# A change to a kernel

A Trainium2 kernel in raw Bass. Each change is traced through the code before it is run; then its result is given, and at the end why.

## The inputs

From the reference program:

~~~python
kernel_name = 'mk_adaln_attn_ffn_d1_seqx_r8_0cfcb1'
~~~

The reference program's inputs, by name, type and shape:

~~~text
x: float32 [8, 128, 128]
cond_1024: float32 [8, 128]
L0_cond_Wx: float32 [128, 128]
L0_cond_Wh: float32 [128, 128]
L0_cond_b: float32 [128]
L0_attn_latent_w: float32 [128, 36]
L0_attn_latent_b: float32 [36]
L0_attn_Wd_w: float32 [16, 128, 36]
L0_attn_Wd_b: float32 [16, 36]
L0_attn_out_w: float32 [576, 128]
L0_attn_out_b: float32 [128]
L0_cond2_conv_b: float32 [128]
L0_cond2_Wp: float32 [128, 128]
L0_cond2_bp: float32 [128]
L0_cond2_Ws: float32 [128, 64]
L0_cond2_bs: float32 [64]
L0_cond2_A_log: float32 [64]
L0_cond2_dt_log: float32 [64]
L0_cond2_Wo: float32 [64, 128]
L0_cond2_bo: float32 [128]
L0_ffn_Wqkv: float32 [6, 128, 3072]
L0_ffn_q_scale: float32 [6, 64]
L0_ffn_k_scale: float32 [6, 64]
L0_ffn_Wo: float32 [6, 1024, 128]
L0_ffn_ln_g: float32 [6, 128]
L0_ffn_ln_b: float32 [6, 128]
L0_ffn_W1: float32 [6, 128, 682]
L0_ffn_b1: float32 [6, 682]
L0_ffn_W2: float32 [6, 341, 128]
L0_ffn_b2: float32 [6, 128]
~~~

## The kernel

This version passes the check below. Parts that the changes do not touch are left out, as marked.

~~~python
from contextlib import ExitStack
import concourse.bass as bass
import numpy as np
from concourse import mybir
ALU = mybir.AluOpType
ACT = mybir.ActivationFunctionType
AX_X = mybir.AxisListType.X
F32 = mybir.dt.float32
BF16 = mybir.dt.bfloat16
F32R = mybir.dt.float32r
I32 = mybir.dt.int32
P = 128
NB = 8
T = 128
D = 128
MASKED = -1e30
AH, AL = 16, 36
ODD = 64
SN = 64
HT_AT = 3
DEPTH, FH, FD, WIN = 6, 16, 64, 32
# ... lines 22 to 37 left out
SUM_BANKS_X = REST_BANKS_H
REST_BANKS_X = MINUS_BANKS_H
OWN_BANKS = (6, 7)
# ... lines 41 to 46 stand in the diff
    inv_freq = (1.0 / 10000.0 ** (half / FD)).astype(np.float32)
    t = np.arange(T, dtype=np.float32)
    freqs = t[:, None] * inv_freq[None, :]
    base = ((half + 0.4 * FD) / (1.4 * FD)).astype(np.float32)
    power = (t - T // 2) / np.float32(WIN // 2)
    scale = (base[None, :] ** power[:, None]).astype(np.float32)
    cos, sin = np.cos(freqs), np.sin(freqs)
    rot = [np.concatenate(a, 1) for a in (
        (SCORE_SCALE * cos * scale, SCORE_SCALE * cos * scale), (SCORE_SCALE * sin * scale, -SCORE_SCALE * sin * scale),
        (cos / scale, cos / scale), (sin / scale, -sin / scale))]
# ... lines 57 to 60 left out
    return {
        "rope": np.stack(rot, 1).astype(np.float32),
        "eye": np.eye(P, dtype=np.float32),
# ... lines 64 to 71 left out
def heads_of(tile, n, d=FD):
    return tile.rearrange("p (h d) -> p h d", d=d)
def program(nc, A, out):
    ctx = ExitStack()
    with ctx:
# ... lines 77 to 80 left out
        bank = ctx.enter_context(nc.psum_tensor("bank", [P, 8, BANK], F32))
        eye = sb("eye", [P, P])
# ... lines 83 to 107 left out
        wo2 = sb("wo2", [SN, D])
        bo2 = sb("bo2", [P, D])
# ... lines 110 to 122 left out
        X = sb("X", [P, NB, D])
# ... lines 124 to 135 left out
        v_tok = sb("v_tok", [P, 2, FH, FD])
        kvT = sb("kvT", [ODD + AL, 2, T])
        kv = sb("kv", [P, 2, ODD])
# ... lines 139 to 145 stand in the diff
        decay = sb("decay", [SN, NB, T])
        small = sb("small", [SN, 8])
        bpc = sb("bpc", [D, 1])
        xs = sb("xs", [P, 2, D])
        xsT = sb("xsT", [D, 2, T])
# ... lines 151 to 227 left out
        in_gate = sem("in_gate")
# ... lines 229 to 294 left out
        g_proj = sem("g_proj")
        g_pre = sem("g_pre")
        g_v = sem("g_v")
        g_a = sem("g_a")
        g_out = sem("g_out")
        g_y = sem("g_y")
        warm_ready = sem("warm_ready")
        xs_ready = sem("xs_ready")
        xT_ready = sem("xT_ready")
        xsT_ready = sem("xsT_ready")
        qkv_ready = sem("qkv_ready")
# ... lines 306 to 345 left out
        x_ready = sem("x_ready")
# ... lines 347 to 360 left out
        def value(eng, x):
            return x if isinstance(x, int) else eng.snap(x)
        def place(eng, unit):
            return value(eng, unit % NB), value(eng, unit // NB), value(eng, (unit // NB) % 2)
        def one(tile, n):
            return tile[:, n] if isinstance(n, int) else tile[:, bass.ds(n, 1)].rearrange(
                "p a n -> p (a n)")
        def column(name):
            return A[name].rearrange("(p a) -> p a", a=1)
        def over_rows(ap, n):
            return ap.rearrange("(a n) -> a n", a=1).to_broadcast([P, n])
        @block.sync
        def _(sp):
            sp.dma_start(x_tok[:], A["x"].rearrange("b t c -> t b c")).then_inc(in_x, 16)
            sp.dma_start(eye[:], A["eye"]).then_inc(in_x, 16)
# ... lines 376 to 379 left out
            sp.dma_start(rnn_b[:], column("L0_cond_b")).then_inc(in_rnn, 16)
# ... lines 381 to 387 left out
            sp.dma_start(conv_b[:], column("L0_cond2_conv_b")).then_inc(in_const, 16)
            sp.dma_start(bp[:], column("L0_cond2_bp")).then_inc(in_const, 16)
            sp.wait_ge(pool_up, 1)
            for at in (0, ODD):
                sp.dma_start(latw[:, at:at + AL], A["L0_attn_latent_w"]).then_inc(in_att, 16)
                sp.dma_start(latb[at:at + AL, :], column("L0_attn_latent_b")).then_inc(in_att, 16)
# ... lines 394 to 399 left out
                             A["L0_attn_out_w"].rearrange("(k o l) c -> o l k c", o=2, l=AL)[at // ODD]).then_inc(in_att, 16)
            sp.dma_start(outb[:], over_rows(A["L0_attn_out_b"], D)).then_inc(in_att, 16)
            sp.dma_start(ws[:], A["L0_cond2_Ws"]).then_inc(in_gate, 16)
# ... lines 403 to 410 stand in the diff
                def row(name):
                    return A[name][bass.ds(layer, 1)]
                for dst, src in (
# ... lines 414 to 416 left out
                    (b1[:, half], row("L0_ffn_b1").to_broadcast([P, 2 * FI])),
                    (w2[:, half, 0:2], row("L0_ffn_W2")[:, 0:256].rearrange("a (k p) c -> p (a k) c", p=P)),
                    (w2[0:FI - 256, half, 2], row("L0_ffn_W2")[:, 256:FI].rearrange("a p c -> p (a c)")),
                    (b2[:, half], row("L0_ffn_b2").to_broadcast([P, D])),
                ):
                    sp.dma_start(dst, src).then_inc(in_w, 16)
            def send_diagonals_x(step, slot):
                for d in range(2):
                    src = x_part[d][:, step, :] if isinstance(step, int) else x_part[d][:, bass.ds(step, 1), :].rearrange(
                        "p a n -> p (a n)")
                    dst = bass.AP(ring.tensor, (slot * P * 2 + d) * NB * D, [[2 * NB * D + 1, P], [D, NB], [1, 1]])
                    sp.dma_start(dst, src.unsqueeze(2), allow_slow_non_contiguous=True).then_inc(diag_x_sent, 16)
            def bring_diagonals_x(slot, half):
                rows = slice(4 * half, 4 * half + 4)
                sp.dma_start(diag[1][:, :, rows, :].bitcast(F32), ring[slot][:, :, rows, :]).then_inc(diag_x_ready[half], 16)
# ... lines 432 to 451 left out
            with sp.Fori(0, T // RING) as turn:
                for u in range(RING):
                    t = RING * turn + u
# ... lines 455 to 466 left out
            for layer in range(2, DEPTH):
                sp.wait_ge(in_w, LAYER_LOADS * layer)
                sp.wait_ge(x_ready, NB * layer)
# ... lines 470 to 474 left out
        def _(pool):
# ... lines 476 to 510 left out
            pool.memset(decay[:], 1.0).then_inc(pool_up, 1)
# ... lines 512 to 520 left out
            def triangle(n, src, half, done):
                rows = slice(4 * half, 4 * half + 4)
                pool.tensor_tensor(tri[n][:, rows, :], upto[:].unsqueeze(1).to_broadcast([P, 4, D]),
                                   src[:, rows].unsqueeze(2).to_broadcast([P, 4, D]), ALU.mult).then_inc(done, 1)
            def place_sums_x(half, count):
                rows = slice(4 * half, 4 * half + 4)
# ... lines 527 to 530 left out
                pool.tensor_scalar(adds[:, rows, 0:D - 1, 2], src[:, :, 0:D - 1], -1.0, OFFSET, ALU.mult, ALU.add).then_inc(
                    sum_placed_x, 1)
            def diagonal(n, d, half, values, done):
                rows = slice(4 * half, 4 * half + 4)
                pool.tensor_tensor(diag[n][:, d, rows, :], eye[:].unsqueeze(1).to_broadcast([P, 4, D]),
                                   values.unsqueeze(2).to_broadcast([P, 4, D]), ALU.mult).then_inc(done, 1)
# ... lines 537 to 539 left out
            pool.tensor_scalar(minus_eye, eye[:], -1.0, None, ALU.mult).then_inc(rnn_const, 1)
# ... lines 541 to 566 left out
            pool.tensor_tensor(x_tok[:], x_tok[:], outb[:].unsqueeze(1).to_broadcast([P, NB, D]),
                               ALU.add).then_inc(pool_up, 1)
            def keep(i, par, new, mid, old, ahead):
                if mid:
                    pool.wait_ge(a_x1, value(pool, i))
                    pool.tensor_copy(one(X1, value(pool, i - 1)), x1s[:, 1 - par, :]).then_inc(a_kept, 1)
            slots(pool, NB, 3, keep)
            def slot(i, par, new, score, mid, old, ahead):
                def link(ins, semaphore, count):
                    ins.then_inc(semaphore, 1)
                    pool.wait_ge(semaphore, count)
                i = value(pool, i)
                def rotated(c):
# ... lines 580 to 584 left out
                    pool.tensor_tensor(o, c_, s_[:, :, ::-1, :], ALU.add).then_inc(rot_sum, 1)
# ... lines 586 to 593 left out
                def scaled(c):
                    pool.wait_ge(rot_sum, four + (c + 1))
                    pool.tensor_tensor(heads_of(qk[:, c, :], 8), heads_of(qk[:, c, :], 8),
                                       rs[:, c, :].unsqueeze(2).to_broadcast([P, 8, FD]),
                                       ALU.mult).then_inc(qk_ready, 1)
# ... lines 599 to 602 left out
                def add_bias():
                    half = place(pool, i - 2)[2]
                    pool.tensor_tensor(xmb[:, par, :], xm[:, par, :], one(b2, half), ALU.add).then_inc(xmb_ready, 1)
# ... lines 606 to 627 left out
        def _(act):
            act.wait_ge(xT_pe, 2)
            act.copy(xT[:, 0:T, 4:8].rearrange("c t b -> c b t"), heads_of(bank[:, 1, :], 4, T)).then_inc(xT_sb, 1)
            act.wait_ge(bp_pe, 1)
            act.activation(bpc[:], bank[:, 3, 0:1], ACT.Identity, bias=bp[:], scale=1.0).then_inc(bpc_ready, 1)
            def lower_h(first):
                for n in (first, first + 1):
                    ins = act.activation(diag[0][:, 1, n, :], eye[:], ACT.Copy, scale=part[:, 1, n:n + 1])
                ins.then_inc(diag_lower_h[1], 1)
            def triangle_mid():
                for n in (2, 3):
                    ins = act.activation(tri[0][:, n, :], upto[:], ACT.Copy, scale=h_now[:, n:n + 1])
                ins.then_inc(tri_h_mid, 1)
            def take_sums_x(half, count):
                sums_ = bank[:, SUM_BANKS_X[half], :]
                act.wait_ge(sum_ready[1], count)
                act.activation(guess_x[:, 4 * half:4 * half + 4, 1:], sums_.rearrange("p (n k) -> p n k", k=D),
                               ACT.Identity, bias=offset[:, 1:2], scale=1.0).then_inc(guessed, 1)
                act.activation(bank[:, REST_BANKS_X[half], :], sums_, ACT.Identity, bias=offset[:, 0:1],
                               scale=-1.0).then_inc(less_guess, 1)
            def copy_guess_h(half, count):
                act.wait_ge(sum_ready[0], count)
                act.copy(guess_h[:, 4 * half:4 * half + 4, :], bank_rows(GUESS_BANKS_H[half])).then_inc(guess_copied, 1)
            def less_guess_of_h():
                act.activation(bank[:, REST_BANKS_H[1], :], bank[:, GUESS_BANKS_H[1], :], ACT.Copy,
                               scale=-1.0).then_inc(less_guess_h, 1)
            def place_minus_h(half):
                act.activation(minus_h[half][:, :, 0:D - 1], bank_rows(GUESS_BANKS_H[half])[:, :, 0:D - 1], ACT.Copy,
                               scale=-1.0).then_inc(minus_placed[half], 1)
            def place_rests_x(half, count):
                act.wait_ge(rest_ready[1], count)
                act.copy(adds[:, 4 * half:4 * half + 4, :, 0],
# ... lines 660 to 667 left out
            with act.Fori(0, T) as t:
# ... lines 669 to 686 left out
                act.wait_ge(rest_placed_x, counts[1])
                take_sums_x(0, counts[2])
                take_sums_x(1, counts[3])
# ... lines 690 to 696 stand in the diff
                def exp(n, sub):
                    act.wait_ge(a_sub, sub)
                    act.activation(prob[:, 1024 * n:1024 * n + 1024], prob[:, 1024 * n:1024 * n + 1024], ACT.Exp,
                                   scale=float(D // AH) ** -0.5).then_inc(a_exp, 1)
                def probs(c):
                    act.wait_ge(a_pT, four + (c - 3))
                    act.copy(probT[:, 4 * c:4 * c + 4, :], heads_of(bank[:, 4 + c % 2, :], 4, T)).then_inc(a_pTe, 1)
                if new:
                    act.wait_ge(a_kv, i + 1)
                    act.activation(kvT[:, par, :], bank[0:ODD + AL, 7, 0:T], ACT.Identity, bias=latb[:],
                                   scale=1.0).then_inc(a_kvT, 1)
                if mid:
                    exp(1, two)
# ... lines 710 to 721 stand in the diff
                    act.activation(one(gate_u, b), bank[0:SN, 0, T:2 * T], ACT.Identity, bias=bs[:], scale=1.0)
                    act.activation(one(gate_c, b), bank[SN:2 * SN, 0, 0:T], ACT.Tanh, bias=bpc[SN:2 * SN, :],
                                   scale=1.0).then_inc(g_pre, 1)
# ... lines 725 to 729 left out
                if mid:
                    for c in (0, 1):
                        act.wait_ge(a_pv, two + (c - 1))
                        act.copy(attT[:, 4 * c:4 * c + 4, :], heads_of(bank[:, 6 + c, :], 4, T)).then_inc(a_zTe, 1)
# ... lines 734 to 752 stand in the diff
                two = value(act, 2 * i)
                def square(c):
                    act.wait_ge(qkv_ready, value(act, 6 * i) + (c + 1))
# ... lines 756 to 758 left out
                def values(c):
# ... lines 760 to 762 left out
                    act.copy(v_tok[:, par, 8 * c:8 * c + 8, :], heads_of(bank[:, c, :], 8)).then_inc(v_ready, 1)
                def probs(c):
                    act.wait_ge(pT_ready[c % 2], two + (c // 2 - 3))
                    act.copy(probT[:, 4 * c:4 * c + 4, :], heads_of(bank[:, 4 + c % 2, :], 4, T)).then_inc(
                        pT_copied[c % 2], 1)
                def turned(c):
# ... lines 769 to 771 left out
                    act.copy(dst[:, h:h + 4, :], heads_of(bank[:, 4 + c % 2, :], 4, T)).then_inc(qkT_copied[c % 2], 1)
                def exp_of_rows():
                    act.wait_ge(s_sub, i)
                    act.activation(prob[:, 0:1024], prob[:, 0:1024], ACT.Exp).then_inc(s_exp[0], 1)
                def exp_of_heads():
                    act.wait_ge(s_less, i)
                    for h in range(8):
                        at = (h % 4) * T
                        ins = act.activation(prob[:, 1024 + h * T:1024 + (h + 1) * T], bank[:, 2 + h // 4, at:at + T],
                                             ACT.Exp, bias=less_mx[:, 1, h:h + 1], scale=1.0,
                                             accum_out=den[:, 1, h:h + 1])
                    ins.then_inc(s_exp[1], 1)
                def attended(c):
                    act.wait_ge(attT_ready[c], i - 1)
                    act.copy(attT[:, 4 * c:4 * c + 4, :], heads_of(bank[:, 4 + c, :], 4, T)).then_inc(attT_copied[c], 1)
                def normed():
                    layer = place(act, i - 3)[1]
                    act.wait_ge(xnT_ready, i - 2)
                    act.activation(xnT[:], bank[:, 6, 0:T], ACT.Identity, scale=ln_g[:, bass.ds(layer, 1)],
                                   bias=ln_b[:, bass.ds(layer, 1)]).then_inc(xnT_copied, 1)
# ... lines 792 to 797 left out
                def hidden():
                    act.wait_ge(hgT_ready, i - 2)
                    act.copy(hgT[:, 0:2, :], heads_of(bank[:, 7, 0:2 * T], 2, T))
                    act.copy(hgT[0:FI - 256, 2, :], bank[0:FI - 256, 7, 2 * T:3 * T]).then_inc(hgT_copied, 1)
# ... lines 802 to 827 left out
                table(ACT.Exp, 2)
# ... lines 829 to 832 left out
                if ahead:
                    bring(i + 1, 1 - par)
# ... lines 835 to 840 left out
                if ahead:
                    shifted(i + 1, 1 - par)
                if score:
# ... lines 844 to 851 stand in the diff
        @block.vector
        def _(dve):
            dve.memset(ones_row[:], 1.0).then_inc(ones_ready, 1)
            dve.memset(o_fin[:], 0.0).then_inc(zeros_ready, 1)
            dve.wait_ge(xT_pe, 1)
            dve.tensor_copy(xT[:, 0:T, 0:4].rearrange("c t b -> c b t"), heads_of(bank[:, 0, :], 4, T)).then_inc(xT_sb, 1)
# ... lines 858 to 867 left out
            for link in (2, 3):
                dve.memset(fix_keep[:, :, :, link:10:3], 1.0)
# ... lines 870 to 882 left out
            def open_step(this):
                dve.wait_ge(h_made, this)
                if not isinstance(this, int):
                    dve.wait_ge(h_ready, value(dve, this - 1))
                dve.tensor_copy(h_now[:], h_own).then_inc(h_static, 1)
                dve.tensor_tensor(tri[0][:, 0:2, :], upto[:].unsqueeze(1).to_broadcast([P, 2, D]),
                                  h_own[:, 0:2].unsqueeze(2).to_broadcast([P, 2, D]), ALU.mult).then_inc(tri_h_first, 1)
# ... lines 890 to 892 left out
            def difference_h(half, count):
                rows = slice(4 * half, 4 * half + 4)
                dst = bank_rows(REST_BANKS_H[half])
                dve.wait_ge(guess_copied, count)
                dve.tensor_scalar(dst[:, :, 0:1], guess_h[:, rows, 0:1], -1.0, None, ALU.mult)
                dve.tensor_tensor(dst[:, :, 1:], bank_rows(GUESS_BANKS_H[half])[:, :, 0:D - 1], guess_h[:, rows, 1:],
                                  ALU.subtract).then_inc(diff_ready, 1)
            def fold_x(half):
                rows = slice(4 * half, 4 * half + 4)
                return dve.tensor_reduce(minus_h[half][:, :, D - 1], chain[:, rows, :], AX_X, ALU.add)
            def fold_h(half):
                return dve.tensor_reduce(pre[:, 4 * half:4 * half + 4], links_h[half], mybir.AxisListType.XY, ALU.add)
# ... lines 905 to 907 left out
            def products(dst, a, b):
                return tt(dst, a.unsqueeze(3).to_broadcast([P, a.shape[1], 2, 2]),
                          b.unsqueeze(2).to_broadcast([P, a.shape[1], 2, 2]), ALU.mult)
            def tanh():
# ... lines 912 to 956 left out
                n_g = tt(links[:, :, :, 1:3], high.rearrange("p n a k -> p (n a) k").unsqueeze(3).to_broadcast([P, 3 * NB, 3, 2]),
                         signs[:].unsqueeze(1).unsqueeze(1).to_broadcast([P, 3 * NB, 3, 2]), ALU.mult)
# ... lines 959 to 961 left out
                n_t = step(dve.tensor_tensor_scan(
                    fix_trace[:].rearrange("p n a k -> p (n a k)"), fix_keep.rearrange("p n a k -> p (n a k)"),
                    fix_add.rearrange("p n a k -> p (n a k)"), 0.0, ALU.mult, ALU.add))
                n_l = tt(quot_part[:, :, 1], nq, quot_part[:, :, 0], ALU.subtract)
                n_b = tt(q0_big, q0, big, ALU.mult)
                tt(q_keep[:, :, Q_TERMS - 1], rc, big, ALU.mult)
# ... lines 968 to 970 left out
                tt(q_seq[:, :, Q_TERMS - 1], q0_big, small_x, ALU.add)
                after(n_t)
                tt(q_seq[:, :, 0], clamped, fix_trace[:, :, 1, 8], ALU.mult)
                after(tt(q_seq[:, :, 5], nq, fix_trace[:, :, 2, 9], ALU.mult))
                dve.tensor_tensor_scan(
                    q_trace.rearrange("p n k -> p (n k)"), q_keep.rearrange("p n k -> p (n k)"),
                    q_seq[:].rearrange("p n k -> p (n k)"), 0.0, ALU.mult, ALU.add).then_inc(h_made, 1)
# ... lines 978 to 988 left out
            dve.tensor_copy(bias_at, rnn_b[:].to_broadcast([P, NB])).then_inc(x_split, 1)
            open_step(1)
            with dve.Fori(0, T // UNROLL) as turn:
                count[0] = 0
                dve.sem_clear(rnn_op)
                for u in range(UNROLL):
                    t = UNROLL * turn + u
# ... lines 996 to 1010 left out
            def maxima(n, ready, done_max, done_sub, count):
                scores = bank[:, 2:4, :].rearrange("p a (h t) -> p (a h) t", t=T)
                dve.wait_ge(ready, count + 1)
                dve.tensor_reduce(mx[:, n, :], scores, AX_X, ALU.max).then_inc(done_max, 1)
# ... lines 1015 to 1021 stand in the diff
                    rows = prob[:, 1024 * n:1024 * n + 1024].rearrange("p (h t) -> p h t", t=T)
                    count = two + (n - 1)
                    dve.wait_ge(a_exp, count)
                    dve.tensor_reduce(den[:, n, :], rows, AX_X, ALU.add).then_inc(a_den, 1)
# ... lines 1026 to 1028 left out
                    dve.tensor_tensor(rows, rows, rden[:, 8 * n:8 * n + 8].unsqueeze(2).to_broadcast([P, 8, T]),
                                      ALU.mult).then_inc(a_norm, 1)
                if mid:
                    normalise_latent(0)
                if new:
                    for c in (0, 1):
                        dve.wait_ge(a_q, 2 * i + (c + 1))
                        dve.tensor_tensor(qT[0:ODD + AL, 4 * c:4 * c + 4, :], heads_of(bank[0:ODD + AL, c, :], 4, T),
                                          wdb[:, 4 * c:4 * c + 4].unsqueeze(2).to_broadcast([ODD + AL, 4, T]),
                                          ALU.add).then_inc(a_qT, 1)
                if mid:
                    normalise_latent(1)
# ... lines 1041 to 1046 stand in the diff
                    if not (isinstance(i, int) and i < 3):
                        dve.wait_ge(a_kept, i - 2)
                    dve.tensor_tensor(x1s[:, 1 - par, :], bank[:, 6, 0:D], one(x_tok, j), ALU.add).then_inc(a_x1, 1)
# ... lines 1050 to 1080 stand in the diff
                    layer = place(dve, i)[1]
                def rotate(c):
                    head = heads_of(bank[:, c % 2, :], 8)
# ... lines 1084 to 1086 left out
                    for n, dst in ((0, rot_c), (1, rot_s)):
                        table = rope_l[:, bass.ds(layer, 1), 2 * (c % 2) + n, :]
                        ins = dve.tensor_tensor(heads_of(dst[:, c % 2, :], 8), head, table.to_broadcast([P, 8, FD]),
                                                ALU.mult)
                    ins.then_inc(rot_ready, 1)
                def squares(c):
                    dve.tensor_reduce(ss[:, c, :], heads_of(sq[:, c % 2, :], 8), AX_X, ALU.add).then_inc(ss_ready, 1)
# ... lines 1094 to 1099 left out
                def subtract():
                    dve.wait_ge(s_max, i)
                    dve.tensor_tensor(rows_of(0), scores, less_mx[:, 0, :].unsqueeze(2).to_broadcast([P, 8, T]),
                                      ALU.add).then_inc(s_sub, 1)
                def denominators():
                    dve.wait_ge(s_exp[0], i)
                    dve.tensor_reduce(den[:, 0, :], rows_of(0), AX_X, ALU.add).then_inc(s_den, 1)
# ... lines 1107 to 1112 left out
                def normalise(n):
                    dve.wait_ge(s_rden[n], i)
                    dve.tensor_tensor(rows_of(n), rows_of(n),
                                      rden[:, 8 * n:8 * n + 8].unsqueeze(2).to_broadcast([P, 8, T]),
                                      ALU.mult).then_inc(p_ready, 1)
                two = value(dve, 2 * i)
                if old:
                    batch_k, _, half_k = place(dve, i - 3)
                    bias = one(b1, half_k)
                    count = value(dve, 2 * i - 5)
                if mid:
                    mine = xm[:, par, :]
                def gate_bias():
                    dve.wait_ge(hg_ready, count)
                    dve.tensor_tensor(gate_in[:], bank[:, 7, 0:FI], bias[:, FI:2 * FI], ALU.add).then_inc(gate_ready, 1)
                def value_bias():
                    dve.wait_ge(hg_ready, count + 1)
                    dve.tensor_tensor(bank[:, 6, 0:FI], bank[:, 6, 0:FI], bias[:, 0:FI], ALU.add).then_inc(val_ready, 1)
                def gated():
                    dve.wait_ge(val_ready, i - 2)
                    dve.wait_ge(gelu_ready, i - 2)
                    dve.tensor_tensor(hg[:], bank[:, 6, 0:FI], gate_g[:], ALU.mult).then_inc(mul_ready, 1)
                def add_attended():
                    dve.wait_ge(o_ready, i - 1)
                    dve.tensor_tensor(mine, bank[:, 6, 0:D], one(X, place(dve, i - 2)[0]), ALU.add).then_inc(xm_ready, 1)
# ... lines 1138 to 1145 left out
                def add_hidden():
                    dve.wait_ge(y_ready, i - 2)
                    dve.wait_ge(xmb_ready, i - 2)
                    dve.tensor_tensor(one(X, batch_k), bank[:, 7, 0:D], xmb[:, 1 - par, :], ALU.add).then_inc(x_ready, 1)
                def norm():
                    dve.wait_ge(rstd_ready, i - 1)
                    dve.tensor_scalar(xn[:, 0:64], mine[:, 0:64], mv[:, 0:1], rstd[:, 1:2], ALU.subtract, ALU.mult)
                    dve.tensor_scalar(xn[:, 64:128], bank[:, 6, 0:64], mv[:, 0:1], rstd[:, 1:2], ALU.subtract,
                                      ALU.mult).then_inc(xn_ready, 1)
# ... lines 1155 to 1188 left out
                if old:
                    add_hidden()
                if mid:
# ... lines 1192 to 1197 stand in the diff
            dve.tensor_tensor(o_fin[:], X[:], X1[:], ALU.add).then_inc(fin_ready, 1)
        @block.tensor
        def _(pe):
            pe.wait_ge(in_x, 64)
            for half in range(2):
                for b in range(4):
                    ins = pe.transpose(bank[:, half, b * T:(b + 1) * T], x_tok[:, 4 * half + b, :], eye[:])
                ins.then_inc(xT_pe, 1)
            pe.transpose(bank[:, 2, 0:NB], cond[:], eye[0:NB, 0:NB]).then_inc(cond_pe, 1)
# ... lines 1207 to 1225 left out
            def rests_x(half, count, landed):
                a, b = 4 * half, 4 * half + 4
                at = bank[:, REST_BANKS_X[half], :]
                rows = at.rearrange("p (n k) -> p n k", k=D)
                pe.wait_ge(guessed, count)
                pe.wait_ge(less_guess, count)
                pe.matmul(rows, eye[:], guess_x[:, a:b, 0:D], start=False, stop=True, skip_group_check=True)
# ... lines 1233 to 1242 left out
            for bnk in REST_BANKS_X:
                ins = pe.matmul(bank[:, bnk, :], eye[:], x_tok[:, 0:4, :].rearrange("p n k -> p (n k)"), start=True, stop=True)
# ... lines 1245 to 1251 left out
            with pe.Fori(0, T) as t:
# ... lines 1253 to 1263 left out
                for half in range(2):
                    if half == 0:
                        pe.wait_ge(diff_ready, this)
                    else:
                        pe.wait_ge(guess_copied, counts[1])
                        pe.wait_ge(less_guess_h, this)
                        pe.matmul(bank_rows(REST_BANKS_H[1])[:, :, 1:], eye[:], guess_h[:, 4:8, 0:D - 1], start=False,
# ... lines 1271 to 1282 left out
            def transposed(dst, src, cols, n, done):
                for m in range(n):
                    ins = pe.transpose(dst[:, m * T:(m + 1) * T], src[:, cols + m * P:cols + (m + 1) * P], eye[:])
# ... lines 1286 to 1288 left out
            def probs_transposed(c, done):
                for m in range(4):
                    at = prob_block(4 * c + m)
                    ins = pe.transpose(bank[:, 4 + c % 2, m * T:(m + 1) * T], prob[:, at:at + P], eye[:])
# ... lines 1293 to 1296 left out
            def scores(n, q, k, width, done):
                for m in range(4):
                    for odd in (0, 1):
                        rows = slice(64 * odd, 64 * odd + width)
# ... lines 1301 to 1307 stand in the diff
                two = value(pe, 2 * i)
                def probs(c):
                    pe.wait_ge(a_norm, two + (c // 2 - 1))
                    if c >= 2:
                        pe.wait_ge(a_pTe, four + (c - 5))
                    elif old:
                        pe.wait_ge(a_pTe, four + (c - 5))
                    probs_transposed(c, a_pT)
                def all_scores(n):
# ... lines 1317 to 1320 left out
                    scores(n, qT, lambda rows, m: kvT[rows, par, :], AL, a_s)
                if new:
# ... lines 1323 to 1326 left out
                    for c in (0, 1):
                        if mid:
                            pe.wait_ge(a_qT, two + (c - 1))
                        if c == 0 and later:
                            pe.wait_ge(g_pre, i - 2)
# ... lines 1332 to 1336 left out
                    pe.transpose(bank[:, 7, T:T + ODD + AL], kvT[:, par, :], eye[0:ODD + AL, 0:ODD + AL]).then_inc(
                        a_kn, 1)
                if mid:
                    probs(0)
# ... lines 1341 to 1346 stand in the diff
                    pe.wait_ge(a_x1, i - 1)
                    pe.transpose(bank[:, 1, 0:T], x1s[:, par, :], eye[:]).then_inc(a_x1T, 1)
                    pe.wait_ge(a_x1Te, i - 1)
                    if later and not new:
                        pe.wait_ge(g_pre, i - 2)
                    for tap in range(NB):
                        pe.matmul(bank[:, 0, 0:T], conv_w[:, tap, :], x1T[:, par, tap:tap + T],
                                  start=(tap == 0), stop=(tap == NB - 1))
                    pe.matmul(bank[0:SN, 0, T:2 * T], ws[:], x1T[:, par, NB - 1:], start=True,
                              stop=True).then_inc(g_proj, 1)
                if mid:
# ... lines 1358 to 1363 left out
                    for c in (0, 1):
                        for m in range(4):
                            for odd in (0, 1):
                                ins = pe.matmul(bank[ODD * odd:ODD * odd + ODD, 6 + c, m * T:(m + 1) * T],
                                                kv[:, 1 - par, :], probT[:, 8 * c + 2 * m + odd, :], start=True, stop=True)
# ... lines 1369 to 1374 stand in the diff
                        ins = pe.matmul(bank[:, 6, 0:D], attT[:, m, :], outw[:, m, :], start=(m == 0), stop=(m == AH // 2 - 1))
                    ins.then_inc(a_o, 1)
            pe.wait_ge(in_att, IN_ATT)
            pe.wait_ge(in_gate, IN_GATE)
            pe.wait_ge(pool_up, 3)
            pe.wait_ge(h_ready, T + 1)
            pe.wait_ge(bpc_ready, 1)
            pe.wait_ge(diag_x_ready[0], 16 * T + 32)
            pe.wait_ge(diag_x_sent, 32 * (T + RING))
# ... lines 1384 to 1400 stand in the diff
                    _, layer, half = place(pe, i)
                    pe.wait_ge(in_w, LAYER_LOADS * layer + LAYER_LOADS)
                    w = one(qkv_w, half)
                    pe.wait_ge(xsT_ready, i + 1)
                def project(c):
# ... lines 1406 to 1408 left out
                    elif score:
                        pe.wait_ge(v_ready, two + (c - 1))
                    pe.matmul(bank[:, c % 2, :], xsT[:, par, :], w[:, at:at + BANK], start=True,
                              stop=True).then_inc(qkv_ready, 1)
                def probs(c):
# ... lines 1414 to 1416 left out
                    elif c < 2:
# ... lines 1418 to 1421 left out
                def turn_qk(c):
# ... lines 1423 to 1425 left out
                    elif c >= 2:
                        pe.wait_ge(qkT_copied[c % 2], two - 1)
                    elif old:
                        pe.wait_ge(attT_copied[c], i - 2)
                    transposed(bank[:, 4 + c % 2, :], qk[:, c, :], 0, 4, qkT_ready[c % 2])
                def masked(n):
                    if n == 1:
                        pe.wait_ge(s_sub, i)
                    elif mid:
                        pe.wait_ge(s_exp[1], i - 1)
                    mask(1)
                def all_scores(n):
                    for which in range(2):
                        pe.wait_ge(qkT_copied[which], two + (n - 1))
                    scores(n, qT, lambda rows, m: kT[rows, m, :], FD, s_ready)
                def values(c):
# ... lines 1442 to 1444 left out
                    for m in range(4):
                        for odd in (0, 1):
                            h = 8 * c + 2 * m + odd
                            ins = pe.matmul(bank[64 * odd:64 * odd + 64, 4 + c, m * T:(m + 1) * T], v_tok[:, par, h, :],
                                            probT[:, h, :], start=True, stop=True)
                    ins.then_inc(attT_ready[c], 1)
                def widen(c):
                    if c == 0:
                        pe.wait_ge(xnT_copied, i - 2)
                        pe.wait_ge(x_ready, i + 5)
# ... lines 1455 to 1466 left out
                def turn_normed():
                    pe.wait_ge(xn_ready, i - 2)
                    pe.transpose(bank[:, 6, 0:T], xn[:], eye[:]).then_inc(xnT_ready, 1)
# ... lines 1470 to 1475 left out
                def shift_up():
                    pe.wait_ge(xm_ready, i - 1)
                    pe.matmul(bank[:, 6, 0:64], shift[:], xm[:, par, 64:128], start=True, stop=True).then_inc(
# ... lines 1479 to 1491 left out
                if old:
                    half_k = place(pe, i - 3)[2]
                    w1_k, w2_k = one(w1, half_k), w2[:, bass.ds(half_k, 1)]
# ... lines 1495 to 1539 left out
                    attention_out()
                if new:
                    project(5)
                if mid:
# ... lines 1544 to 1551 stand in the diff
        "L0_cond2_bp", "L0_cond2_Ws", "L0_cond2_bs", "L0_cond2_A_log", "L0_cond2_dt_log", "L0_cond2_Wo",
        "L0_cond2_bo", "L0_ffn_Wqkv", "L0_ffn_q_scale", "L0_ffn_k_scale", "L0_ffn_Wo", "L0_ffn_ln_g", "L0_ffn_ln_b",
        "L0_ffn_W1", "L0_ffn_b1", "L0_ffn_W2", "L0_ffn_b2"]
_OUT = ((NB, T, D), "float32")
# ... lines 1556 to 1568 left out
~~~

## The check

Each version is built for the chip and then run in the instruction-level simulator with its race detector on. The run must end, and the outputs must be finite and agree with the reference within bounds. A version can fail by a data race, a semaphore race, a deadlock, NaN or inf, wrong values, a read of memory that it has not written, or a refusal by the build. The simulator fills memory that was never written with NaN and refuses most reads of bytes that still belong to an earlier tile. The race detector takes semaphore waits and drains, with what follows from them, as order. Queue order serves between TensorE's matmuls and transposes, except in the row-tile case below; on another engine it does not order a compute instruction's write after an earlier compute instruction's read, whatever the distance. It also counts as data races, when nothing orders them, two engines on one PSUM bank and 32-partition quadrant, reads included; two matmuls from different row tiles of one tiling mode into one bank and quadrant; and two Pool instructions in which different Q7 cores both read or both write the same 16 partitions, the cores being counted from each operand's start partition. A wait on an engine's compute instruction covers its earlier compute instructions. Most reads of SBUF or PSUM bytes last written under another tensor's name are refused, padding included.

## Change 1, to the kernel above

~~~diff
--- before.py
+++ after.py
@@ -41,6 +41,7 @@
 Q_TERMS = 7
 OFFSET = 12.0
 UNROLL = 4
+GATE_BANKS = (2, 6)
 RING = 4
 def constants():
     half = np.arange(0, FD, 2, dtype=np.float32)
@@ -139,7 +140,8 @@
         x1s = sb("x1s", [P, 2, D])
         x1T = sb("x1T", [D, 2, NB - 1 + T])
         gate_z = sb("gate_z", [SN, NB * T + 2])
-        gate_zb = gate_z[:, 0:NB * T].rearrange("p (b t) -> p b t", t=T)
+        gate_zb = gate_z[:, 2:].rearrange("p (b t) -> p b t", t=T)
+        gate_cols = [slice(0, 2 + NB // 2 * T), slice(2 + NB // 2 * T, 2 + NB * T)]
         gate_e = sb("gate_e", [SN, NB * T + 2])
         gate_c = sb("gate_c", [SN, NB, T])
         gate_u = sb("gate_u", [SN, NB, T])
@@ -403,8 +405,8 @@
             sp.dma_start(bs[:], column("L0_cond2_bs")).then_inc(in_gate, 16)
             sp.dma_start(wo2[:], A["L0_cond2_Wo"]).then_inc(in_gate, 16)
             sp.dma_start(bo2[:], over_rows(A["L0_cond2_bo"], D)).then_inc(in_gate, 16)
-            sp.dma_start(gate_z[:, NB * T:NB * T + 1], column("L0_cond2_A_log")).then_inc(in_gate, 16)
-            sp.dma_start(gate_z[:, NB * T + 1:NB * T + 2], column("L0_cond2_dt_log")).then_inc(in_gate, 16)
+            sp.dma_start(gate_z[:, 0:1], column("L0_cond2_A_log")).then_inc(in_gate, 16)
+            sp.dma_start(gate_z[:, 1:2], column("L0_cond2_dt_log")).then_inc(in_gate, 16)
             for src, dst in (("L0_ffn_ln_g", ln_g), ("L0_ffn_ln_b", ln_b)):
                 sp.dma_start(dst[:], A[src].rearrange("l c -> c l"), allow_slow_non_contiguous=True).then_inc(in_gate, 16)
             def load_layer(layer, half):
@@ -690,7 +692,26 @@
                 act.wait_ge(x_scanned, this)
                 place_rests_x(0, counts[2])
             place_rests_x(1, 2 * T + 2)
+            def bring(unit, par):
+                act.wait_ge(x_ready, unit + 1)
+                act.copy(xs[:, par, :], one(X, place(act, unit)[0])).then_inc(xs_ready, 1)
+            def shifted(unit, par):
+                act.wait_ge(xT_ready, unit + 1)
+                act.copy(xsT[0:64, par, :], bank[0:64, 4, 0:T])
+                act.copy(xsT[64:128, par, 1:T], bank[64:128, 4, 0:T - 1]).then_inc(xsT_ready, 1)
+            def gate_exp(half):
+                cols = gate_cols[half]
+                act.wait_ge(g_pre, (half + 1) * NB // 2)
+                act.activation(gate_e[:, cols], gate_z[:, cols], ACT.Abs).then_inc(g_a, 1)
+                act.wait_ge(g_a, 3 * half + 1)
+                act.activation(gate_e[:, cols], gate_e[:, cols], ACT.Exp, scale=-1.0).then_inc(g_a, 1)
+            def gate_log(half):
+                cols = gate_cols[half]
+                act.wait_ge(g_a, 3 * half + 2)
+                act.activation(gate_e[:, cols], gate_e[:, cols], ACT.Ln, bias=1.0).then_inc(g_a, 1)
             def latent(i, par, new, mid, old, ahead):
+                last_two = isinstance(i, int) and i >= NB
+                first = last_two and i == NB
                 i = value(act, i)
                 four = value(act, 4 * i)
                 two = value(act, 2 * i)
@@ -710,12 +731,20 @@
                 if new:
                     act.wait_ge(a_kn, i + 1)
                     act.copy(kv[:, par, 0:AL], bank[:, 7, T:T + AL]).then_inc(a_kna, 1)
+                if first:
+                    gate_exp(0)
                 if mid:
                     probs(0)
                     probs(1)
+                if last_two and not first:
+                    bring(0, 0)
                 if old:
                     act.wait_ge(a_x1T, i - 1)
                     act.copy(x1T[:, par, NB - 1:], bank[:, 1, 0:T]).then_inc(a_x1Te, 1)
+                    if first:
+                        gate_log(0)
+                    elif last_two:
+                        shifted(0, 0)
                     b = value(act, i - 2)
                     act.wait_ge(g_proj, b + 1)
                     act.activation(one(gate_zb, b), bank[0:SN, 0, 0:T], ACT.Identity, bias=bpc[0:SN, :], scale=1.0)
@@ -734,19 +763,8 @@
             act.wait_ge(in_att, IN_ATT)
             act.wait_ge(in_gate, IN_GATE)
             slots(act, NB, 3, latent)
-            act.wait_ge(g_pre, NB)
-            act.activation(gate_e[:], gate_z[:], ACT.Abs).then_inc(g_a, 1)
-            act.wait_ge(g_a, 1)
-            act.activation(gate_e[:], gate_e[:], ACT.Exp, scale=-1.0).then_inc(g_a, 1)
-            act.wait_ge(g_a, 2)
-            act.activation(gate_e[:], gate_e[:], ACT.Ln, bias=1.0).then_inc(g_a, 1)
-            def bring(unit, par):
-                act.wait_ge(x_ready, unit + 1)
-                act.copy(xs[:, par, :], one(X, place(act, unit)[0])).then_inc(xs_ready, 1)
-            def shifted(unit, par):
-                act.wait_ge(xT_ready, unit + 1)
-                act.copy(xsT[0:64, par, :], bank[0:64, 4, 0:T])
-                act.copy(xsT[64:128, par, 1:T], bank[64:128, 4, 0:T - 1]).then_inc(xsT_ready, 1)
+            gate_exp(1)
+            gate_log(1)
             def slot(i, par, new, score, mid, old, ahead):
                 i = value(act, i)
                 four = value(act, 4 * i)
@@ -844,8 +862,6 @@
                     exp_of_heads()
                 if new:
                     values(1)
-            bring(0, 0)
-            shifted(0, 0)
             act.copy(warm[:], eye[:, 0:2]).then_inc(warm_ready, 1)
             act.wait_ge(warm_ready, 1)
             slots(act, UNITS, 4, slot)
@@ -1015,7 +1031,35 @@
                 dve.wait_ge(done_max, count + 1)
                 dve.tensor_tensor(prob[:, 1024 * n:1024 * n + 1024].rearrange("p (h t) -> p h t", t=T), scores,
                                   mx[:, n, :].unsqueeze(2).to_broadcast([P, 8, T]), ALU.subtract).then_inc(done_sub, 1)
+            last = [0]
+            def link(ins):
+                last[0] += 1
+                ins.then_inc(g_v, 1)
+                dve.wait_ge(g_v, last[0])
+            def gate(half):
+                cols, rows = gate_cols[half], slice(NB // 2 * half, NB // 2 * (half + 1))
+                dve.wait_ge(g_a, 3 * half + 1)
+                link(dve.tensor_scalar(gate_z[:, cols], gate_z[:, cols], 0.0, None, ALU.max))
+                dve.wait_ge(g_a, 3 * half + 3)
+                link(dve.tensor_tensor(gate_z[:, cols], gate_z[:, cols], gate_e[:, cols], ALU.add))
+                dt = gate_z[:, 1:2]
+                if half == 0:
+                    link(dve.tensor_scalar(small[:, 0:1], gate_z[:, 0:1], dt, None, ALU.mult))
+                    link(dve.tensor_scalar(small[:, 1:2], small[:, 0:1], -1.0, 1.0, ALU.mult, ALU.add))
+                    dve.tensor_scalar(decay[:], decay[:], small[:, 1:2], None, ALU.mult)
+                drive = gate_e[:, 2 + NB // 2 * T * half:2 + NB // 2 * T * (half + 1)]
+                flat_u = gate_u[:, rows, :].rearrange("p b t -> p (b t)")
+                link(dve.scalar_tensor_tensor(out=drive, in0=gate_zb[:, rows, :].rearrange("p b t -> p (b t)"), scalar=dt,
+                                              in1=flat_u, op0=ALU.mult, op1=ALU.mult))
+                link(dve.tensor_tensor_scan(flat_u, decay[:, rows, :].rearrange("p b t -> p (b t)"), drive, 0.0,
+                                            ALU.mult, ALU.add))
+                dve.tensor_tensor(gate_c[:, rows, :], gate_c[:, rows, :], gate_u[:, rows, :], ALU.mult).then_inc(g_y, 1)
+            def gate_out(half):
+                dve.wait_ge(g_out, half + 1)
+                dve.tensor_tensor(X[:, 4 * half:4 * half + 4, :], heads_of(bank[:, GATE_BANKS[half], :], 4, D),
+                                  bo2[:].unsqueeze(1).to_broadcast([P, 4, D]), ALU.add).then_inc(x_ready, NB // 2)
             def latent(i, par, new, mid, old, ahead):
+                first = isinstance(i, int) and i == NB
                 i = value(dve, i)
                 two = value(dve, 2 * i)
                 def normalise_latent(n):
@@ -1041,6 +1085,9 @@
                 if new:
                     maxima(0, a_s, a_mx, a_sub, 2 * i)
                     maxima(1, a_s, a_mx, a_sub, 2 * i + 1)
+                if first:
+                    gate(0)
+                    gate_out(0)
                 if mid:
                     j = value(dve, i - 1)
                     dve.wait_ge(a_o, i)
@@ -1050,31 +1097,8 @@
             dve.wait_ge(in_att, IN_ATT)
             dve.wait_ge(pool_up, 3)
             slots(dve, NB, 3, latent)
-            last = [0]
-            def link(ins):
-                last[0] += 1
-                ins.then_inc(g_v, 1)
-                dve.wait_ge(g_v, last[0])
-            dve.wait_ge(g_a, 1)
-            link(dve.tensor_scalar(gate_z[:], gate_z[:], 0.0, None, ALU.max))
-            dve.wait_ge(g_a, 3)
-            link(dve.tensor_tensor(gate_z[:], gate_z[:], gate_e[:], ALU.add))
-            rate, dt = gate_z[:, NB * T:NB * T + 1], gate_z[:, NB * T + 1:NB * T + 2]
-            link(dve.tensor_scalar(small[:, 0:1], rate, dt, None, ALU.mult))
-            link(dve.tensor_scalar(small[:, 1:2], small[:, 0:1], -1.0, 1.0, ALU.mult, ALU.add))
-            dve.tensor_scalar(decay[:], decay[:], small[:, 1:2], None, ALU.mult)
-            flat_u = gate_u[:].rearrange("p b t -> p (b t)")
-            link(dve.scalar_tensor_tensor(out=gate_e[:, 0:NB * T], in0=gate_z[:, 0:NB * T], scalar=dt, in1=flat_u,
-                                          op0=ALU.mult, op1=ALU.mult))
-            link(dve.tensor_tensor_scan(flat_u, decay[:].rearrange("p b t -> p (b t)"), gate_e[:, 0:NB * T], 0.0,
-                                        ALU.mult, ALU.add))
-            link(dve.tensor_tensor(gate_c[:], gate_c[:], gate_u[:], ALU.mult))
-            dve.tensor_copy(small[:, 2:3], small[:, 1:2]).then_inc(g_y, 1)
-            for c in (0, 1):
-                dve.wait_ge(g_out, c + 1)
-                dve.tensor_tensor(X[:, 4 * c:4 * c + 4, :], heads_of(bank[:, c, :], 4, D),
-                                  bo2[:].unsqueeze(1).to_broadcast([P, 4, D]), ALU.add).then_inc(x_ready, NB // 2)
             def slot(i, par, new, score, mid, old, ahead):
+                opening = isinstance(i, int) and i == 0
                 i = value(dve, i)
                 four = value(dve, 4 * i)
                 if new:
@@ -1192,6 +1216,9 @@
                     norm()
                 if score:
                     normalise(1)
+                if opening:
+                    gate(1)
+                    gate_out(1)
             slots(dve, UNITS, 4, slot)
             dve.wait_ge(a_kept, NB)
             dve.wait_ge(x_ready, NB + UNITS)
@@ -1301,7 +1328,18 @@
                         ins = pe.matmul(bank[:, 2 + odd, m * T:(m + 1) * T], q[rows, 4 * n + m, :], k(rows, 4 * n + m),
                                         start=False, stop=True, skip_group_check=True)
                 ins.then_inc(done, 1)
+            def turn(unit, par):
+                pe.wait_ge(xs_ready, unit + 1)
+                pe.transpose(bank[:, 4, 0:T], xs[:, par, :], eye[:]).then_inc(xT_ready, 1)
+            def gate_out(half):
+                pe.wait_ge(g_y, half + 1)
+                for b in range(4):
+                    ins = pe.matmul(bank[:, GATE_BANKS[half], b * D:(b + 1) * D], gate_c[:, 4 * half + b, :], wo2[:],
+                                    start=True, stop=True)
+                ins.then_inc(g_out, 1)
             def latent(i, par, new, mid, old, ahead):
+                last_two = isinstance(i, int) and i >= NB
+                first = last_two and i == NB
                 later = not isinstance(i, int) or i >= 3
                 i = value(pe, i)
                 four = value(pe, 4 * i)
@@ -1341,6 +1379,8 @@
                     probs(1)
                 if new:
                     all_scores(0)
+                if last_two and not first:
+                    turn(0, 0)
                 if old:
                     if new:
                         pe.wait_ge(a_qT, two + 2)
@@ -1369,6 +1409,8 @@
                         ins.then_inc(a_pv, 1)
                 if new:
                     all_scores(1)
+                if first:
+                    gate_out(0)
                 if mid:
                     pe.wait_ge(a_zTe, two)
                     for m in range(AH // 2):
@@ -1384,17 +1426,11 @@
             pe.wait_ge(rest_placed_x, 2 * T + 2)
             pe.wait_ge(tri_h_first, T + 1)
             slots(pe, NB, 3, latent)
-            pe.wait_ge(g_y, 1)
-            for half in range(2):
-                for b in range(4):
-                    ins = pe.matmul(bank[:, half, b * D:(b + 1) * D], gate_c[:, 4 * half + b, :], wo2[:],
-                                    start=True, stop=True)
-                ins.then_inc(g_out, 1)
-            def turn(unit, par):
-                pe.wait_ge(xs_ready, unit + 1)
-                pe.transpose(bank[:, 4, 0:T], xs[:, par, :], eye[:]).then_inc(xT_ready, 1)
             def slot(i, par, new, score, mid, old, ahead):
+                opening, third = (isinstance(i, int) and i == n for n in (0, 2))
                 i = value(pe, i)
+                if third:
+                    pe.wait_ge(x_ready, NB)
                 four = value(pe, 4 * i)
                 two = value(pe, 2 * i)
                 if new:
@@ -1544,8 +1580,8 @@
                     shift_up()
                 if old:
                     narrow()
-            pe.wait_ge(x_ready, NB)
-            turn(0, 0)
+                if opening:
+                    gate_out(1)
             slots(pe, UNITS, 4, slot)
 _INS = ["x", "cond_1024", "L0_cond_Wx", "L0_cond_Wh", "L0_cond_b", "L0_attn_latent_w", "L0_attn_latent_b",
         "L0_attn_Wd_w", "L0_attn_Wd_b", "L0_attn_out_w", "L0_attn_out_b", "L0_cond2_conv_b", "L0_cond2_Wp",
~~~

### Trace

1. The diff in order, hunk by hunk.
 - `GATE_BANKS = (2, 6)`: gate output moves from PSUM banks 0 and 1 to 2 and 6.
 - `gate_z`: the two parameter columns move to 0 and 1, `gate_zb` starts at column 2, and `gate_cols` gives 0:514 and 514:1026.
 - SP: the two parameter DMAs target columns 0 and 1.
 - ACT: `bring` and `shifted` move up; `gate_exp` and `gate_log` work on halves with `g_pre` and `g_a`. At latent slot 8 come `gate_exp(0)` and `gate_log(0)`; at slot 9 `bring(0, 0)` and `shifted(0, 0)`; after the slots `gate_exp(1)` and `gate_log(1)`. The late `bring` and `shifted` go.
 - DVE: `gate(0)` and `gate_out(0)` in latent slot 8; `gate(1)` and `gate_out(1)` at the end of slot 0 of the second phase. The `small[:, 2:3]` copy goes.
 - PE: `turn(0, 0)` in latent slot 9 and `gate_out(0)` in slot 8. The wait on `g_y` between phases, and `pe.wait_ge(x_ready, NB)` with `turn(0, 0)` before the second phase, are removed. `gate_out(1)` ends slot 0; `x_ready >= 8` is awaited at slot 2.

2. Columns. Batch b occupies 2+128b to 130+128b. Batches 0-3 end at 514, which matches `slice(0, 2 + NB // 2 * T)`; batches 4-7 end at 1026, the tensor width. `drive` is 2:514, then 514:1026. `dt = gate_z[:, 1:2]` is finished in half 0 and lies outside half 1's columns. The DMA writes of columns 0 and 1 are covered by `act.wait_ge(in_gate, IN_GATE)`. Closed.

3. `g_pre` and `g_a`. The body of `slots` is left out; the flags give unit i-2 as the old one. At i = 8, ACT has made `g_pre` 6, so the wait for 4 passes, and batches 0-3 are complete. Abs makes `g_a` 1, Exp 2, Ln 3; half 1 makes 4, 5, 6. DVE overwrites `gate_z[:, cols]` only after `dve.wait_ge(g_a, 3 * half + 1)`, so the Abs read has ended. It adds `gate_e` after 3 or 6. ACT writes of batches 6 and 7 go to other columns. Closed.

4. DVE chain. Each dependent pair goes through `link`; the unlinked decay multiply is earlier than the linked `scalar_tensor_tensor`, whose wait covers it before the scan. All of `decay` is multiplied once, in half 0. Does half 1's scan lose state? It starts at batch 4 with 0.0; the flat original crossed batches, so the reset at each batch start must come from `decay`, whose setup after the memset is left out. Nothing in the diff alters it. The final product increments `g_y` to 1, then 2.

5. Could slot 8 deadlock? DVE normalises both halves before `gate(0)`, so PE gets `a_norm` 15 and 16. ACT runs `gate_exp(0)`, the probs copies, then waits `a_x1T` 7, which needs DVE's slot 7 and, of DVE's slot 8, only the normalisation before `gate(0)`. `gate_log(0)` gives `g_a` 3, and ACT continues to the attended copies. PE waits `g_y` 1 after its `a_pv` matmuls, gives `g_out` 1, and goes on to `a_o` 8. DVE waits `a_o` only after `gate_out(0)`. No cycle.

6. Bank 2. Its last latent readers are the slot 7 maxima and subtraction on DVE, before `g_y` 1, so PE's gate matmuls are ordered. The DVE read increments `x_ready` by 4; ACT's `bring(0, 0)` waits for 1, and PE's `turn(0, 0)` waits `xs_ready` 1. Every PE write to bank 2 in the second phase follows. Closed.

7. Slot 9. ACT: `bring(0, 0)`, wait `a_x1T` 8, copy to `x1T` with `a_x1Te` 8, then `shifted(0, 0)`, which increments `xsT_ready` to 1. Only after that come `act.wait_ge(g_proj, b + 1)` with b = 7 and the three reads of bank 0: `bank[0:SN, 0, 0:T]`, `bank[0:SN, 0, T:2 * T]` and `bank[SN:2 * SN, 0, 0:T]`, the last making `g_pre` 8. PE: `turn(0, 0)` to bank 4, after ACT's last probs copies through `xs_ready`; then the `x1s` transpose, `a_x1Te` 8, `g_pre` 7, the conv and `ws` matmuls into bank 0, `g_proj` 8. No cycle here either. Bank 4 is closed.

8. Who protects bank 0 from PE's next write? Previously PE waited `g_y` 1, which followed ACT's `g_pre` 8 through `g_a`. That wait is gone; `slots(pe, NB, 3, latent)` is followed directly by the second phase. In slot 0 PE waits `in_w` and `pe.wait_ge(xsT_ready, i + 1)`, that is 1. `project(0)` then writes `bank[:, c % 2, :]`, the whole of bank 0. At i = 0 `score` is false, so the printed `elif score` wait on `v_ready` does not apply; the branch above it is left out and is untouched.

9. Does `xsT_ready` 1 imply the reads of bank 0 are done? It covers only ACT instructions up to `shifted(0, 0)`, and the reads come after it in ACT's order. PE's last `g_pre` wait is 7, and 8 is the one needed. `xs_ready` 1 is earlier still. `in_w` comes from loads, not from ACT's reads.

10. Might `turn(1, ...)` supply the order before `project(0)`? ACT's `bring(i + 1)` follows its latent work, so `xs_ready` 2 would. PE's call order in the slot is left out. The printed preamble makes `xsT_ready` the gate of the projections, and the printed ACT `bring` stands late in its slot, after `table(ACT.Exp, 2)`; no printed line places a turn first. The printed evidence therefore leaves the write and the reads unordered. The timing is tight as well: both sides are released near `g_proj` 8, with ACT still holding three reads while PE can stream 512 columns. The Trainium skill's PSUM page states that TensorE writing while ScalarE accesses the same bank and quadrant collides, without arbitration.

11. Bank 1 for `project(1)`: ACT's copy from it precedes `shifted(0, 0)`, so `xsT_ready` covers it. Closed.

12. Bank 6 for `gate_out(1)`: DVE read it for `a_x1` at slot 8, before `g_y` 2. The next PE use as attention output begins with `mid` at slot 2, after `x_ready` 8. `gate(1)` needs `g_a` 4 and 6, made before ACT's second phase, so slot 0 does not deadlock. ACT's brings of units 1-3 need `x_ready` at most 4, and that of unit 4 needs 5, met by 8. Closed.

13. Weighing. Arithmetic, counts and queues hold. The fault is the lost order on bank 0: `project(0)` of slot 0 is released by `xsT_ready` 1 while ACT's batch 7 reads are still due. The forecast is a data race reported there, before any wrong value is compared; the remaining doubt is the unseen call order in the PE slot.

Verdict before the run: it fails with a data race (chance of passing: 12 in 100).

### Result

The version failed with a data race.

~~~text
PsumBankConflict: PSUM bank conflict (core 0): Activation READ(bank) and the earlier PE WRITE(bank) both use PSUM bank 0, partitions 0-31, and nothing orders them: the earlier instruction is PE instruction #4256 and engine Activation is only synchronized with PE instructions through #4255.
Prior Instruction I-4129 :  PE Matmult wait:S[xsT_ready]>=1 out=[dt.float32@bank_set:[[4096, 128], [1, 512]]] in=[dt.float32@qkv_w_set:[[6144, 128], [1, 512]], dt.float32@xsT_set:[[256, 128], [1, 128]]] start_tensor_calc=True stop_tensor_calc=True tile_size=(128, 128) tile_position=(0, 0)  update:S[qkv_ready]++1
Current Instruction I-1263 : ACT Activation wait:S[g_proj]>=8 out=[dt.float32@gate_z_set+898:[[1026, 64], [1, 128]]] in=[dt.float32@bank_set:[[4096, 64], [1, 128]], dt.float32@bpc_set:[[1, 64], [1, 1]], 1, 0] func=ActivationFunctionType.Identity 
~~~

## Trying a fix

Steps 8 and 9 found this fault: PE #4256, the matmul released by `xsT_ready` 1, writes bank 0, while ACT's read into `gate_z` at 898, batch 7, waits only for `g_proj` 8. PE must wait for `g_pre` 8, raised after all three reads, before `project(0)`.

~~~diff
--- before.py
+++ after.py
@@ -1427,4 +1427,5 @@
             pe.wait_ge(tri_h_first, T + 1)
             slots(pe, NB, 3, latent)
+            pe.wait_ge(g_pre, NB)
             def slot(i, par, new, score, mid, old, ahead):
                 opening, third = (isinstance(i, int) and i == n for n in (0, 2))
~~~

`g_pre` reaches 8 on the last of ACT's three bank 0 reads, so the wait orders them all before `project(0)`. ACT needs only `g_proj` 8 from PE by then, already issued, so no cycle arises. The gate work of both halves keeps its new place. A second fault may hide in the left-out slot bodies, mainly around banks 2 and 6 or buffers once covered by `x_ready` 8; the printed waits cover the known cases. Chance of passing: 85 in 100.

The patched version passed the check.

The patched version passed the check, so the run confirms that the one added wait orders the pair that the detector had reported, and no other fault showed; it was not run on a chip. The wait cures the fault. It holds all of PE's second phase behind ACT's last bank 0 reads, though only the writes to bank 0 needed that order. Moving `shifted(0, 0)` behind those reads in latent slot 9 is another place to mend, untested.

## Why change 1 failed

The deciding rule is the check's: two engines on one PSUM bank and quadrant must be ordered. Before the change, PE's `pe.wait_ge(g_y, 1)` followed `g_pre` 8 through `g_a`, and ACT's `shifted(0, 0)` came after the reads too. The Trainium skill's PSUM page says that the chip does not arbitrate such a pair and raises `PSUM_COLLISION`. A chip is exposed to harm (not run).

The trace in hindsight. Steps 7 to 9 decided it, and they hold. The recount agrees: `a_norm` 15 and 16, `a_x1T` 7 then 8, `g_a` 1 to 6, and columns meeting at 514 and ending at 1026. Steps 8 and 10 leaned on left-out lines, the first branch in `project` and the place of the next `turn`; the message settles that neither ordered the pair. Step 4's reset of `decay` rests on left-out setup; the passing run supports it. Steps 5, 7 and 12 on deadlock are supported by the patched version, which differs by one wait.

To carry over. When a handoff is moved earlier on its producer's queue and a wait between two phases is dropped, list the producer's accesses that now come after the handoff. For each shared buffer or PSUM bank, show that waits, directly or through other waits, still order them before the consumer's next conflicting access.
